# A change to a kernel

A Trainium2 kernel in raw Bass. Each change is traced through the code before it is run; then its result is given, and at the end why.

## The inputs

From the reference program:

~~~python
kernel_name = 'mk_dlrm_tower_d1_rec_r8_a0dd41'
~~~

The reference program's inputs, by name, type and shape:

~~~text
r_dense_t: float32 [2048, 256]
ids: int32 [2048, 26]
tbl_0: float32 [1000, 64]
tbl_1: float32 [1000, 64]
tbl_2: float32 [1250, 64]
tbl_3: float32 [1000, 64]
tbl_4: float32 [1250, 64]
tbl_5: float32 [125000, 64]
tbl_6: float32 [1250, 64]
tbl_7: float32 [1000, 64]
tbl_8: float32 [12500, 64]
tbl_9: float32 [1250, 64]
tbl_10: float32 [1000, 64]
tbl_11: float32 [1250, 64]
tbl_12: float32 [125000, 64]
tbl_13: float32 [1000, 64]
tbl_14: float32 [1000, 64]
tbl_15: float32 [1250, 64]
tbl_16: float32 [12500, 64]
tbl_17: float32 [125000, 64]
tbl_18: float32 [1000, 64]
tbl_19: float32 [12500, 64]
tbl_20: float32 [1250, 64]
tbl_21: float32 [1000, 64]
tbl_22: float32 [1000, 64]
tbl_23: float32 [1250, 64]
tbl_24: float32 [1000, 64]
tbl_25: float32 [1250, 64]
W_top1: float32 [768, 512]
b_top1: float32 [512]
W_top2: float32 [512, 256]
b_top2: float32 [256]
W_top3: float32 [256, 1]
L0_rec_Wd: float32 [128, 256]
L0_rec_gd: float32 [128]
L0_rec_bd: float32 [128]
L0_rec_Ws: float32 [128, 64]
L0_rec_gs: float32 [128]
L0_rec_bs: float32 [128]
L0_rec_Wsi: float32 [32, 26]
L0_rec_gsi: float32 [32]
L0_rec_bsi: float32 [32]
L0_rec_Wl: float32 [512, 528]
L0_rec_gl: float32 [512]
L0_rec_bl: float32 [512]
~~~

## The kernel

This version passes the check below. Parts that the changes do not touch are left out, as marked.

~~~python
from contextlib import ExitStack
import concourse.bass as bass
from concourse import mybir
F32 = mybir.dt.float32
I32 = mybir.dt.int32
F32R = mybir.dt.float32r
ALU = mybir.AluOpType
ACT = mybir.ActivationFunctionType
AX_X = mybir.AxisListType.X
P = 128
BATCH = 2048
N_TABLES = 26
D_SPARSE = 64
D_DENSE = 256
E = 128
PROJ = 32
MAXD = 512
DIMS_IN_USE = 384
TOP1 = 512
TOP2 = 256
EPS = 1e-5
TILES = BATCH // P
QUAD = 4
GROUPS = P // QUAD
CHUNKS = 8
GPC = GROUPS // CHUNKS
SLOTS = GPC * QUAD
ROWS = QUAD * N_TABLES
MIX_K = ROWS + 1
BLOCKS = P * N_TABLES // P // 2
ZCOLS = PROJ + 2
EXTRA = 66
CONST_ROW = 64
ZK = DIMS_IN_USE // P
DK = D_DENSE // P
BATCHES = [(0, 4), (4, 7), (7, 10), (10, 13)]
LAST_PAIR = TILES // 2 - 1
PAIR_Q = 8
PAIR_CHUNKS = 5
PAIR_PARTS = [(0, 16, 0, 0, 0), (16, 16, 0, 1, 0), (8, 16, 8, 2, 0), (24, 8, 8, 3, 0), (24, 8, 24, 3, 64),
              (16, 16, 16, 4, 0)]
ZQ = PAIR_CHUNKS + 1
PAIR_PARTS.append((0, PROJ, PROJ, PAIR_CHUNKS, 0))
ZS_PARTS = [(0, 3), (3, ZQ)]
ZS_DMAS = [QUAD * sum(lo <= cc < hi for _, _, _, cc, _ in PAIR_PARTS) for lo, hi in ZS_PARTS]
WL_STEPS = {0: (0, 1), 1: (2, 3), 2: (4, 5)}
TOP1_PAIRS = [(mo, kc) for mo in range(TOP1 // P) for kc in range(ZK + DK)]
TOP1_STEPS = {5: TOP1_PAIRS[:7], 6: TOP1_PAIRS[7:14], 7: TOP1_PAIRS[14:]}
def at_least(count):
    return max(count, 0) if isinstance(count, int) else count
def columns():
    at, where = 0, {}
    for name, n in (("gp", PAIR_CHUNKS), ("bp", PAIR_CHUNKS), ("gq", PAIR_CHUNKS), ("bq", PAIR_CHUNKS), ("share", PAIR_CHUNKS), ("gd", 1), ("bd", 1), ("gl", ZK), ("bl", ZK),
                    ("b1", TOP1 // P), ("b2", TOP2 // P), ("w3", TOP2 // P), ("gx", 1), ("bx", 1), ("one", 1)):
        where[name] = (at, at + n)
        at += n
    return where, at
def dlrm_tower(nc, rows, ids, row_offsets, dense, ws, mix, bs_row, gs_rows, wd, wl_pairs, wl_x, pick_p, pick_q, ident,
               cols, w1, w2, y):
    where, n_cols = columns()
    with ExitStack() as ctx:
        def sb(name, shape, dt=F32):
            return ctx.enter_context(nc.sbuf_tensor(name, shape, dt))
        def bank(name):
            return ctx.enter_context(nc.psum_tensor(name, [P, 512], F32))
        def sem(name):
            return ctx.enter_context(nc.semaphore(name))
        col = sb("col_sb", [P, n_cols])
        ident_sb = sb("ident_sb", [P, P])
# ... lines 70 to 79 left out
        gs_sb = sb("gs_sb", [ROWS, E])
# ... lines 81 to 94 left out
        w1_sb = sb("w1_sb", [P, ZK + DK, TOP1])
        w2_sb = sb("w2_sb", [P, TOP1 // P, TOP2])
        ones = sb("ones_sb", [P, 1])
        zero_one = sb("zero_one", [P, 2])
        eps = sb("eps_sb", [P, 1])
# ... lines 100 to 108 left out
        sd0 = sb("sd0_sb", [ROWS, 2, GPC])
        r0 = sb("r0_sb", [ROWS, 2, GPC])
        y0s = [sb(f"y0s{b}", [MIX_K, GPC, E]) for b in range(2)]
        y1sq = sb("y1sq", [P, SLOTS, PROJ])
        v1 = sb("v1_sb", [P, SLOTS])
        sd1 = sb("sd1_sb", [P, SLOTS])
# ... lines 115 to 126 left out
        o_mv = sb("o_mv", [P, 2])
        o_sd = sb("o_sd", [P, 1])
        o_r = sb("o_r", [P, 1])
        zn = sb("zn_sb", [P, DIMS_IN_USE])
        zs_hi = sb("zs_hi", [P, ZQ, P], F32R)
        zs_lo = sb("zs_lo", [P, ZQ, P], F32R)
        top_in = sb("top_in", [P, ZK + DK, P])
        h1 = sb("h1_sb", [P, TOP1 // P, P])
        h2 = sb("h2_sb", [P, TOP2 // P, P])
        y_rows = sb("y_rows", [1, TILES, P])
        p_emb = bank("p_emb")
        p_y0 = [bank(f"p_y0_{b}") for b in range(2)]
# ... lines 139 to 142 left out
        p_mlp = bank("p_mlp")
        def c(name, i=0, p0=0, p1=P):
            return col[p0:p1, where[name][0] + i:where[name][0] + i + 1]
        weights_in = sem("weights_in")
        late_weights_in = sem("late_weights_in")
        top_weights_in = sem("top_weights_in")
# ... lines 149 to 160 left out
        sd0_ready = sem("sd0_ready")
        r0_ready = sem("r0_ready")
        y0s_ready = sem("y0s_ready")
        y1_ready = sem("y1_ready")
        sq_ready = sem("sq_ready")
        v1_ready = sem("v1_ready")
        sd1_ready = sem("sd1_ready")
# ... lines 168 to 173 left out
        dense_m_in = sem("dense_m_in")
# ... lines 175 to 183 left out
        o_step = sem("o_step")
        o_sd_ready = sem("o_sd_ready")
        zn_ready = sem("zn_ready")
        z_tp = sem("z_tp")
        z_t_ready = sem("z_t_ready")
        top1_mm = sem("top1_mm")
        zs_hi_ready = sem("zs_hi_ready")
        zs_lo_ready = sem("zs_lo_ready")
        h1_ready = sem("h1_ready")
        top2_mm = sem("top2_mm")
        h2_ready = sem("h2_ready")
        top3_mm = sem("top3_mm")
        y_ready = sem("y_ready")
# ... lines 197 to 209 left out
        SMALL_LOADS, LATE_LOADS, TOP_LOADS = 9, 4, 2
        block = ctx.enter_context(nc.Block())
        def tile_no(it, b):
            return it * 2 + b
        def exists(t):
            return 0 <= t < TILES if isinstance(t, int) else True
        def is_chunk(s):
            return 0 <= s < TILES * CHUNKS if isinstance(s, int) else True
        def walk(engine, pair):
            pair(0)
            pair(1)
            with engine.Fori(2, LAST_PAIR) as it:
                pair(it)
            pair(LAST_PAIR)
            pair(LAST_PAIR + 1)
            pair(LAST_PAIR + 2)
        @block.sync
        def _(sp):
# ... lines 228 to 230 left out
            sp.dma_start(ws_sb[:], ws).then_inc(weights_in, 16)
            sp.dma_start(ident_sb[:], ident).then_inc(weights_in, 16)
            sp.dma_start(mix_sb[0:ROWS], mix).then_inc(weights_in, 16)
            sp.dma_start(wd_sb[:], wd).then_inc(weights_in, 16)
            sp.dma_start(dense_x[0][:], dense[0]).then_inc(dense_x_in[0], 16)
            sp.dma_start(col[:], cols).then_inc(weights_in, 16)
            sp.dma_start(gs_sb[:], gs_rows).then_inc(weights_in, 16)
            for b in range(2):
                sp.dma_start(y0s[b][ROWS:MIX_K], bs_row).then_inc(weights_in, 16)
            sp.dma_start(pick_p_sb[:], pick_p).then_inc(late_weights_in, 16)
            sp.dma_start(pick_q_sb[:], pick_q).then_inc(late_weights_in, 16)
            sp.dma_start(wlx_raw[:], wl_x).then_inc(late_weights_in, 16)
            sp.dma_start(wl_raw[:], wl_pairs).then_inc(late_weights_in, 16)
            sp.dma_start(w1_sb[:], w1).then_inc(top_weights_in, 16)
            sp.dma_start(w2_sb[:], w2).then_inc(top_weights_in, 16)
            sp.wait_ge(mix_sum_ready, 1)
            sp.dma_start(mix_sb[ROWS:MIX_K], mix_sum[:].rearrange("o (j p) -> o j p", j=QUAD)).then_inc(mix_sum_in, 16)
            def tile(it, b):
                t = tile_no(it, b)
                if exists(t - 2):
                    sp.wait_ge(top1_mm, at_least(t - 2))
                    sp.dma_start(top_in[:, ZK:ZK + DK, :], dense[t - 2]).then_inc(dense_m_in, 16)
                if exists(t + 1):
                    sp.wait_ge(x_mm, at_least(t))
# ... lines 255 to 267 left out
            def pair(it):
                for b in range(2):
                    tile(it, b)
            walk(sp, pair)
            sp.wait_ge(y_ready, TILES)
            sp.dma_start(y, y_rows[:]).then_inc(y_out, 16)
            sp.wait_ge(y_out, 16)
# ... lines 275 to 291 left out
            def pair(it):
                for b in range(2):
                    tile(it, b)
            walk(pool, pair)
        @block.tensor
        def _(pe):
            def embed_transposes(t, b, q):
                lo, hi = BATCHES[q]
                pe.wait_ge(emb_lo_ready, at_least(t * 4 + q))
                for i in range(lo, hi):
                    pe.wait_ge(rows_in[b][i], at_least((t - b) * 16 + 32))
                    last = nc.tensor.transpose(p_emb[:, (i - lo) * P:(i - lo + 1) * P],
                                               emb[b][:, i, :, :].rearrange("p h d -> p (h d)"), ident_sb[:])
                last.then_inc(emb_tp, 1)
            def x_matmul(t, b):
                pe.wait_ge(dense_x_in[b], at_least((t - b) * 8 + 16))
                if not isinstance(t, int) or t >= 3:
                    pe.wait_ge(zn_ready, t - 2)
                elif t > 0:
                    pe.wait_ge(wl_extra_ready, 1)
                for kc in range(DK):
                    last = nc.tensor.matmul(p_x, dense_x[b][:, kc, :], wd_sb[:, kc, :],
                                            start=kc == 0, stop=kc == DK - 1)
                last.then_inc(x_mm, 1)
            def fold_matmul():
                pe.wait_ge(late_weights_in, 16 * LATE_LOADS)
                pe.wait_ge(fold_ready, 1)
                pe.wait_ge(sx_ready, 1)
                for cc in range(PAIR_CHUNKS):
                    nc.tensor.matmul(p_out[0:EXTRA, :], fold_z[:, cc, :], wl_raw[:, cc, :], start=cc == 0, stop=False)
                nc.tensor.matmul(p_out[0:EXTRA, :], fold_x[:], wlx_raw[:], start=False, stop=True).then_inc(fold_mm, 1)
            def wl_matmul(t, k):
                if k == 0:
                    sums = min(t + 3, TILES) if isinstance(t, int) else t + 3
                    pe.wait_ge(sx_ready, sums)
                    pe.wait_ge(zs_lo_ready, at_least(2 * t + 1))
                    pe.wait_ge(zn_ready, at_least(t))
                    pe.wait_ge(wl_lo_ready, 1)
                if k == 1:
                    pe.wait_ge(zs_lo_ready, at_least(2 * t + 2))
                for cc in WL_STEPS[k]:
                    n = P if cc < PAIR_CHUNKS else EXTRA
                    for z, w in ((zs_hi, wl_hi), (zs_hi, wl_lo), (zs_lo, wl_hi)):
                        last = nc.tensor.matmul(p_out[:], z[0:n, cc, :], w[0:n, cc, :],
                                                start=cc == 0 and z is zs_hi and w is wl_hi,
                                                stop=cc == ZQ - 1 and z is zs_lo)
                if k == 2:
                    last.then_inc(out_mm, 1)
            def x_transpose(t):
                pe.wait_ge(xn_ready, t + 1)
                nc.tensor.transpose(p_x, xn[:], ident_sb[:]).then_inc(xt_tp, 1)
            def x_sum(t, b):
                pe.wait_ge(x_ready, t + 1)
                nc.tensor.matmul(p_out[CONST_ROW:CONST_ROW + 2, 0:P], zero_one[:], x_t[b][:],
                                 start=True, stop=True, tile_position=(0, CONST_ROW)).then_inc(sx_mm, 1)
            pe.wait_ge(centred, 2)
            nc.tensor.matmul(p_mlp[0:1, 0:P], ones[0:ROWS, :], mix_sb[0:ROWS].rearrange("r j p -> r (j p)"),
                             start=True, stop=True).then_inc(mix_sum_mm, 1)
            pe.wait_ge(weights_in, 16 * SMALL_LOADS)
            x_matmul(0, 0)
            x_transpose(0)
            x_sum(0, 0)
            embed_transposes(0, 0, 0)
            pe.wait_ge(mix_sum_in, 16)
            pe.wait_ge(ws_lo_ready, 1)
            def step(it, b, k):
                t = tile_no(it, b)
                s = t * CHUNKS + k
                if k % 2 == 1 and k < 7 and exists(t):
                    embed_transposes(t, b, (k + 1) // 2)
                if k == 7 and exists(t + 1):
                    embed_transposes(t + 1, 1 - b, 0)
                if is_chunk(s):
                    pe.wait_ge(emb_lo_ready, at_least(t * 4 + k // 2 + 1))
                    pe.wait_ge(y0s_ready, at_least(s - 1))
                    for g2 in range(2):
                        g = 2 * k + g2
                        for x, w in ((emb_hi, ws_hi), (emb_hi, ws_lo), (emb_lo, ws_hi)):
                            last = nc.tensor.matmul(p_y0[k % 2][0:ROWS, g2 * 256:(g2 + 1) * 256],
                                                    x[:, ROWS * g:ROWS * (g + 1)],
                                                    w[:].rearrange("p h e -> p (h e)"),
                                                    start=x is emb_hi and w is ws_hi, stop=x is emb_lo)
                    last.then_inc(y0_ready, 1)
                if is_chunk(s - 1):
                    m = (k - 1) % 2
                    pe.wait_ge(y0s_ready, at_least(s))
                    pe.wait_ge(n_ready, at_least(s - 2))
                    for g in range(GPC):
                        last = nc.tensor.matmul(p_y1[m][:, g * P:(g + 1) * P], y0s[m][:, g, :],
                                                mix_sb[:].rearrange("r j p -> r (j p)"), start=True, stop=True)
                    last.then_inc(y1_ready, 1)
                if is_chunk(s - 3):
                    m = (k - 3) % 2
                    pe.wait_ge(n_ready, at_least(s - 2))
                    pe.wait_ge(zt_ready, at_least(s - 3))
                    for g in range(GPC):
                        for j in range(QUAD):
                            slot = QUAD * g + j
                            last = nc.tensor.matmul(p_z[32 * j:32 * j + 32, g * ZCOLS:(g + 1) * ZCOLS],
                                                    nbuf[m][:, slot, 0:PROJ], nbuf[m][:, slot, :],
                                                    start=True, stop=True, tile_position=(0, 32 * j))
                    last.then_inc(z_ready, 1)
                if k < 3 and exists(t - 2):
                    wl_matmul(t - 2, k)
                if k == 3 and exists(t - 3):
                    pe.wait_ge(h1_ready, at_least(t - 2))
                    for mo in range(TOP2 // P):
                        for kc in range(TOP1 // P):
                            last = nc.tensor.matmul(p_mlp[:, mo * P:(mo + 1) * P], w2_sb[:, kc, mo * P:(mo + 1) * P],
                                                    h1[:, kc, :], start=kc == 0, stop=kc == TOP1 // P - 1)
                    last.then_inc(top2_mm, 1)
                if k == 4 and exists(t - 3):
                    pe.wait_ge(h2_ready, at_least(t - 2))
                    for kc in range(TOP2 // P):
                        last = nc.tensor.matmul(p_mlp[0:1, 0:P], c("w3", kc), h2[:, kc, :],
                                                start=kc == 0, stop=kc == TOP2 // P - 1)
                    last.then_inc(top3_mm, 1)
                if k == 4 and exists(t - 2):
                    pe.wait_ge(zn_ready, at_least(t - 1))
                    pe.wait_ge(y_ready, at_least(t - 2))
                    for kc in range(ZK):
                        last = nc.tensor.transpose(p_mlp[:, kc * P:(kc + 1) * P], zn[:, kc * P:(kc + 1) * P],
                                                   ident_sb[:])
                    last.then_inc(z_tp, 1)
                if k >= 5 and exists(t - 2):
                    if k == 5:
                        pe.wait_ge(z_t_ready, at_least(t - 1))
                        pe.wait_ge(dense_m_in, at_least((t - 1) * 16))
                        pe.wait_ge(top_weights_in, 16 * TOP_LOADS)
                    for mo, kc in TOP1_STEPS[k]:
                        last = nc.tensor.matmul(p_mlp[:, mo * P:(mo + 1) * P], w1_sb[:, kc, mo * P:(mo + 1) * P],
                                                top_in[:, kc, :], start=kc == 0, stop=kc == ZK + DK - 1)
                    if k == 7:
                        last.then_inc(top1_mm, 1)
                if k == 5 and exists(t + 1):
                    x_matmul(t + 1, 1 - b)
                if k == 6 and exists(t + 1):
                    x_transpose(t + 1)
                if k == 7 and exists(t + 1):
                    x_sum(t + 1, 1 - b)
                if k == 3 and isinstance(t, int) and t == 0:
                    fold_matmul()
            def pair(it):
                for b in range(2):
                    for k in range(CHUNKS):
                        step(it, b, k)
            walk(pe, pair)
        @block.scalar
        def _(act):
            def embed_copy(t, q):
                lo, hi = BATCHES[q]
                act.wait_ge(emb_tp, at_least(t * 4 + q + 1))
                act.wait_ge(y0_ready, at_least((t - 1) * CHUNKS + 2 * q + 3))
                nc.scalar.copy(emb_hi[:, lo * P:hi * P], p_emb[:, 0:(hi - lo) * P]).then_inc(emb_hi_ready, 1)
            def x_root(t):
                act.wait_ge(x_step, at_least(t * 3 + 2))
                nc.scalar.activation(x_sd[:], x_mv[:, 1:2], ACT.Sqrt, bias=eps[:]).then_inc(x_sd_ready, 1)
            def x_copy(t, b):
                act.wait_ge(xt_tp, at_least(t + 1))
                act.wait_ge(n_ready, at_least((t - 1) * CHUNKS))
                act.wait_ge(sx_mm, at_least(t - 1))
                nc.scalar.activation(x_t[b][:], p_x, ACT.Identity, scale=c("gd"),
                                     bias=c("bd")).then_inc(x_ready, 1)
            def x_sum_copy(t, b):
                act.wait_ge(sx_mm, t + 1)
                act.wait_ge(zs_lo_ready, at_least(2 * (t - 1)))
                nc.scalar.activation(zs[b][CONST_ROW:CONST_ROW + 2, ZQ - 1, :],
                                     p_out[CONST_ROW:CONST_ROW + 2, 0:P], ACT.Identity,
                                     bias=c("one", 0, CONST_ROW, CONST_ROW + 2)).then_inc(sx_ready, 1)
            act.wait_ge(constants_set, 1)
            act.wait_ge(weights_in, 16 * SMALL_LOADS)
            act.wait_ge(centred, 1)
            nc.scalar.copy(ws_hi[:], ws_sb[:]).then_inc(ws_hi_ready, 1)
            x_root(0)
            x_copy(0, 0)
            x_sum_copy(0, 0)
            embed_copy(0, 0)
            def prepare_weights(k):
                if k == 4:
                    act.wait_ge(fold_mm, 1)
                    nc.scalar.copy(wl_extra[:], p_out[0:EXTRA, :]).then_inc(wl_extra_ready, 1)
                    act.wait_ge(wl_scaled, 1)
                    act.wait_ge(wl_extra_ready, 1)
                    for cc in range(PAIR_CHUNKS):
                        nc.scalar.copy(wl_hi[:, cc, :], wl_raw[:, cc, :])
                    nc.scalar.copy(wl_hi[0:EXTRA, PAIR_CHUNKS, :], wl_extra[:]).then_inc(wl_hi_ready, 1)
            def step(it, b, k):
                t = tile_no(it, b)
                s = t * CHUNKS + k
                if k % 2 == 1 and k < 7 and exists(t):
                    embed_copy(t, (k + 1) // 2)
                if k == 7 and exists(t + 1):
                    embed_copy(t + 1, 0)
                if is_chunk(s - 2):
                    act.wait_ge(v1_ready, at_least(s - 1))
                    nc.scalar.activation(sd1[:], v1[:], ACT.Sqrt, bias=eps[:], scale=1.0 / PROJ
                                         ).then_inc(sd1_ready, 1)
                if is_chunk(s):
                    m = k % 2
                    act.wait_ge(y0_ready, at_least(s + 1))
                    for g in range(GPC):
                        last = nc.scalar.activation(y0sq[:, m, g, :], p_y0[m][0:ROWS, g * E:(g + 1) * E], ACT.Square,
                                                    accum_out=ss[:, m, g:g + 1])
                    last.then_inc(ss_ready, 1)
                    act.wait_ge(ss_ready, at_least(s + 1))
                    nc.scalar.activation(sd0[:, m, :], ss[:, m, :], ACT.Sqrt, bias=eps[0:ROWS], scale=1.0 / E
                                         ).then_inc(sd0_ready, 1)
                if is_chunk(s - 1):
                    m = (k - 1) % 2
                    act.wait_ge(y1_ready, at_least(s))
                    nc.scalar.activation(y1sq[:].rearrange("e s p -> e (s p)"), p_y1[m][:], ACT.Square
                                         ).then_inc(sq_ready, 1)
                if is_chunk(s - 3):
                    kz, bz = (k - 3) % CHUNKS, b if k >= 3 else 1 - b
                    act.wait_ge(z_ready, at_least(s - 2))
                    if kz == 0:
                        for part in range(2):
                            act.wait_ge(zs_in[b][part], at_least(it * (16 * ZS_DMAS[part])))
                    nc.scalar.copy(zt[bz][:, :, GPC * kz:GPC * (kz + 1)].rearrange("p q g -> p g q"),
                                   p_z[:, 0:GPC * ZCOLS].rearrange("p (g q) -> p g q", g=GPC)).then_inc(zt_ready, 1)
                if k == 0 and exists(t - 3):
                    act.wait_ge(top1_mm, at_least(t - 2))
                    for mo in range(TOP1 // P):
                        last = nc.scalar.activation(h1[:, mo, :], p_mlp[:, mo * P:(mo + 1) * P], ACT.Relu,
                                                    bias=c("b1", mo))
                    last.then_inc(h1_ready, 1)
                if k == 3 and exists(t - 2):
                    act.wait_ge(o_step, at_least((t - 2) * 3 + 2))
                    nc.scalar.activation(o_sd[:], o_mv[:, 1:2], ACT.Sqrt, bias=eps[:]).then_inc(o_sd_ready, 1)
                if k == 3 and exists(t - 3):
                    act.wait_ge(top2_mm, at_least(t - 2))
                    for mo in range(TOP2 // P):
                        last = nc.scalar.activation(h2[:, mo, :], p_mlp[:, mo * P:(mo + 1) * P], ACT.Relu,
                                                    bias=c("b2", mo))
                    last.then_inc(h2_ready, 1)
                if k == 4 and exists(t - 3):
                    act.wait_ge(top3_mm, at_least(t - 2))
                    nc.scalar.copy(y_rows[:, t - 3, :], p_mlp[0:1, 0:P]).then_inc(y_ready, 1)
                if k == 5 and exists(t + 1):
                    x_root(t + 1)
                if k == 4 and exists(t - 2):
                    act.wait_ge(z_tp, at_least(t - 1))
                    for kc in range(ZK):
                        last = nc.scalar.activation(top_in[:, kc, :], p_mlp[:, kc * P:(kc + 1) * P], ACT.Identity,
                                                    scale=c("gl", kc), bias=c("bl", kc))
                    last.then_inc(z_t_ready, 1)
                if k in (6, 7) and exists(t - 1):
                    part = k - 6
                    lo, hi = ZS_PARTS[part]
                    act.wait_ge(zs_in[1 - b][part], at_least((it + b) * (16 * ZS_DMAS[part])))
                    if part == 0:
                        act.wait_ge(out_mm, at_least(t - 1))
                    else:
                        act.wait_ge(sx_ready, at_least(t))
                    nc.scalar.copy(zs_hi[:, lo:hi, :], zs[1 - b][:, lo:hi, :]).then_inc(zs_hi_ready, 1)
                if k == 6 and exists(t + 1):
                    x_copy(t + 1, 1 - b)
                if k == 7 and exists(t + 1):
                    x_sum_copy(t + 1, 1 - b)
                if isinstance(t, int) and t == 0:
                    prepare_weights(k)
            def pair(it):
                for b in range(2):
                    for k in range(CHUNKS):
                        step(it, b, k)
            walk(act, pair)
        @block.vector
        def _(dve):
            def x_statistics(t):
                dve.wait_ge(x_mm, at_least(t + 1))
                nc.vector.bn_stats(x_stats[:], p_x).then_inc(x_step, 1)
                dve.wait_ge(x_step, at_least(t * 3 + 1))
                nc.vector.memset(gate_dve[:], 0.0)
                nc.vector.bn_aggr(x_mv[:], x_stats[:]).then_inc(x_step, 1)
            def x_norm(t):
                dve.wait_ge(x_sd_ready, at_least(t + 1))
                nc.vector.reciprocal(x_r[:], x_sd[:]).then_inc(x_step, 1)
                dve.wait_ge(x_step, at_least(t * 3 + 3))
                dve.wait_ge(xt_tp, at_least(t))
                nc.vector.tensor_scalar(xn[:], p_x, x_mv[:, 0:1], x_r[:], ALU.subtract, ALU.mult
                                        ).then_inc(xn_ready, 1)
            def out_statistics(t):
                dve.wait_ge(out_mm, at_least(t + 1))
                nc.vector.bn_stats(o_stats[:], p_out[:]).then_inc(o_step, 1)
                dve.wait_ge(o_step, at_least(t * 3 + 1))
                nc.vector.memset(gate_dve[:], 0.0)
                nc.vector.bn_aggr(o_mv[:], o_stats[:]).then_inc(o_step, 1)
            def out_norm(t):
                dve.wait_ge(o_sd_ready, at_least(t + 1))
                nc.vector.reciprocal(o_r[:], o_sd[:]).then_inc(o_step, 1)
                dve.wait_ge(o_step, at_least(t * 3 + 3))
                nc.vector.tensor_scalar(zn[:], p_out[:, 0:DIMS_IN_USE], o_mv[:, 0:1], o_r[:],
                                        ALU.subtract, ALU.mult).then_inc(zn_ready, 1)
            def embed_rest(t, q):
                lo, hi = BATCHES[q]
                dve.wait_ge(emb_hi_ready, at_least(t * 4 + q + 1))
                nc.vector.tensor_tensor(emb_lo[:, lo * P:hi * P], p_emb[:, 0:(hi - lo) * P],
                                        emb_hi[:, lo * P:hi * P].bitcast(F32), ALU.subtract).then_inc(emb_lo_ready, 1)
            def indices(b):
                nc.vector.tensor_tensor(idx[:, b, :], ids_raw[:, b, :], offs[:], ALU.add).then_inc(idx_ready, 1)
# ... lines 592 to 607 left out
            nc.vector.reduce_sum(ws_mean[:], ws_sb[:], axis=AX_X).then_inc(mean_step, 1)
            nc.vector.reduce_sum(mix_mean[:], mix_sb[0:ROWS], axis=AX_X).then_inc(mean_step, 1)
            dve.wait_ge(mean_step, 2)
            nc.vector.tensor_scalar(ws_mean[:], ws_mean[:], 1.0 / E, None, ALU.mult).then_inc(mean_step, 1)
            nc.vector.tensor_scalar(mix_mean[:], mix_mean[:], 1.0 / PROJ, None, ALU.mult).then_inc(mean_step, 1)
            dve.wait_ge(mean_step, 4)
            nc.vector.tensor_tensor(ws_sb[:], ws_sb[:], ws_mean[:].unsqueeze(2).to_broadcast([P, 2, E]),
                                    ALU.subtract).then_inc(centred, 1)
            nc.vector.tensor_tensor(mix_sb[0:ROWS], mix_sb[0:ROWS],
                                    mix_mean[:].unsqueeze(2).to_broadcast([ROWS, QUAD, PROJ]),
                                    ALU.subtract).then_inc(centred, 1)
            dve.wait_ge(ws_hi_ready, 1)
            nc.vector.tensor_tensor(ws_lo[:], ws_sb[:], ws_hi[:].bitcast(F32), ALU.subtract).then_inc(ws_lo_ready, 1)
            dve.wait_ge(mix_sum_mm, 1)
            nc.vector.tensor_copy(mix_sum[:], p_mlp[0:1, 0:P]).then_inc(mix_sum_ready, 1)
            x_statistics(0)
            x_norm(0)
            embed_rest(0, 0)
            def prepare_weights(k):
                share = col[:, where["share"][0]:where["share"][1]]
                gq = col[:, where["gq"][0]:where["gq"][1]]
                bq = col[:, where["bq"][0]:where["bq"][1]]
                if k == 2:
                    nc.vector.tensor_tensor(gain_p[:], col[:, where["gp"][0]:where["gp"][1]], share, ALU.mult
                                            ).then_inc(fold_step, 1)
                    nc.vector.tensor_tensor(offset_p[:], col[:, where["bp"][0]:where["bp"][1]], share, ALU.mult
                                            ).then_inc(fold_step, 1)
                    dve.wait_ge(fold_step, 2)
                    nc.vector.tensor_tensor(pair_gain[:], gain_p[:], gq, ALU.mult).then_inc(fold_step, 1)
                    nc.vector.tensor_tensor(sum_p[:], gain_p[:], bq, ALU.mult).then_inc(fold_step, 1)
                    nc.vector.tensor_tensor(sum_q[:], offset_p[:], gq, ALU.mult).then_inc(fold_step, 1)
                    nc.vector.tensor_tensor(sum_pq[:], offset_p[:], bq, ALU.mult).then_inc(fold_step, 1)
                    dve.wait_ge(fold_step, 6)
                    dve.wait_ge(late_weights_in, 16 * LATE_LOADS)
                    for cc in range(PAIR_CHUNKS):
                        nc.vector.tensor_scalar(fold_z[:, cc, 1:2 * PROJ:2], pick_p_sb[:, cc, :], sum_p[:, cc:cc + 1],
                                                None, ALU.mult).then_inc(fold_step, 1)
                        nc.vector.tensor_scalar(fold_z[:, cc, CONST_ROW:CONST_ROW + 1], sum_pq[:, cc:cc + 1],
                                                float(E), None, ALU.mult).then_inc(fold_step, 1)
                    dve.wait_ge(fold_step, 6 + 2 * PAIR_CHUNKS)
                    for cc in range(PAIR_CHUNKS):
                        nc.vector.scalar_tensor_tensor(fold_z[:, cc, 1:2 * PROJ:2], pick_q_sb[:, cc, :],
                                                       sum_q[:, cc:cc + 1], fold_z[:, cc, 1:2 * PROJ:2],
                                                       ALU.mult, ALU.add)
                    nc.vector.tensor_scalar(fold_x[:, 0:2 * PROJ:2], ident_sb[0:PROJ, 0:PROJ], c("gx", 0, 0, PROJ),
                                            None, ALU.mult)
                    nc.vector.tensor_copy(fold_x[:, CONST_ROW + 1:EXTRA], c("bx", 0, 0, PROJ)).then_inc(fold_ready, 1)
                if k == 4:
                    dve.wait_ge(fold_mm, 1)
                    for cc in range(PAIR_CHUNKS):
                        last = nc.vector.tensor_scalar(wl_raw[:, cc, :], wl_raw[:, cc, :], pair_gain[:, cc:cc + 1],
                                                       None, ALU.mult)
                    last.then_inc(wl_scaled, 1)
                    dve.wait_ge(wl_scaled, 1)
                    dve.wait_ge(wl_hi_ready, 1)
                    for cc in range(PAIR_CHUNKS):
                        nc.vector.tensor_tensor(wl_lo[:, cc, :], wl_raw[:, cc, :], wl_hi[:, cc, :].bitcast(F32),
                                                ALU.subtract)
                    nc.vector.tensor_tensor(wl_lo[0:EXTRA, PAIR_CHUNKS, :], wl_extra[:],
                                            wl_hi[0:EXTRA, PAIR_CHUNKS, :].bitcast(F32), ALU.subtract
                                            ).then_inc(wl_lo_ready, 1)
            def step(it, b, k):
                t = tile_no(it, b)
                s = t * CHUNKS + k
                if is_chunk(s - 2):
                    m = k % 2
                    kn, bn = (k - 2) % CHUNKS, b if k >= 2 else 1 - b
                    dve.wait_ge(z_ready, at_least(s - 3))
                    if kn == 0:
                        dve.wait_ge(x_ready, at_least(t + 1))
                    nc.vector.tensor_copy(
                        nbuf[m][:, :, PROJ].rearrange("e (g j) -> e g j", j=QUAD),
                        x_t[bn][:].rearrange("e (j g) -> e g j", j=QUAD)[:, GPC * kn:GPC * (kn + 1), :])
                    dve.wait_ge(sd1_ready, at_least(s - 1))
                    nc.vector.reciprocal(r1[:], sd1[:]).then_inc(r1_ready, 1)
                    dve.wait_ge(r1_ready, at_least(s - 1))
                    nc.vector.tensor_tensor(nbuf[m][:, :, 0:PROJ],
                                            p_y1[m][:].rearrange("e (s p) -> e s p", p=PROJ),
                                            r1[:].unsqueeze(2).to_broadcast([P, SLOTS, PROJ]), ALU.mult
                                            ).then_inc(n_ready, 1)
                if k % 2 == 1 and k < 7 and exists(t):
                    embed_rest(t, (k + 1) // 2)
                if k == 7 and exists(t + 1):
                    embed_rest(t + 1, 0)
                if k == 4 and exists(t - 2):
                    out_norm(t - 2)
                if k == 6 and exists(t + 1):
                    x_norm(t + 1)
                if is_chunk(s):
                    m = k % 2
                    dve.wait_ge(sd0_ready, at_least(s + 1))
                    nc.vector.reciprocal(r0[:, m, :], sd0[:, m, :]).then_inc(r0_ready, 1)
                    dve.wait_ge(r0_ready, at_least(s + 1))
                    dve.wait_ge(y1_ready, at_least(s - 1))
                    for g in range(GPC):
                        last = nc.vector.scalar_tensor_tensor(y0s[m][0:ROWS, g, :], p_y0[m][0:ROWS, g * E:(g + 1) * E],
                                                              r0[:, m, g:g + 1], gs_sb[:], ALU.mult, ALU.mult)
                    last.then_inc(y0s_ready, 1)
                if is_chunk(s - 1):
                    dve.wait_ge(sq_ready, at_least(s))
                    nc.vector.reduce_sum(v1[:], y1sq[:], axis=AX_X).then_inc(v1_ready, 1)
                if k == 5 and exists(t + 1):
                    x_statistics(t + 1)
                if k == 6 and exists(t + 2):
                    dve.wait_ge(ids_in[b], at_least((it + 2) * 16))
                    dve.wait_ge(emb_tp, at_least(t * 4 + 4))
                    indices(b)
                if k == 3 and exists(t - 2):
                    out_statistics(t - 2)
                if k in (6, 7) and exists(t - 1):
                    part = k - 6
                    lo, hi = ZS_PARTS[part]
                    dve.wait_ge(zs_hi_ready, at_least(2 * (t - 1) + part + 1))
                    nc.vector.tensor_tensor(zs_lo[:, lo:hi, :], zs[1 - b][:, lo:hi, :],
                                            zs_hi[:, lo:hi, :].bitcast(F32), ALU.subtract).then_inc(zs_lo_ready, 1)
                if isinstance(t, int) and t == 0:
                    prepare_weights(k)
            def pair(it):
                for b in range(2):
                    for k in range(CHUNKS):
                        step(it, b, k)
            walk(dve, pair)
def lay_out(inputs):
# ... lines 731 to 734 left out
    flat = np.arange(2 * BLOCKS * P).reshape(2 * BLOCKS, P).T
    q = np.arange(PROJ)
    w = {k: a["L0_rec_" + k] for k in ("Wd", "gd", "bd", "Ws", "gs", "bs", "Wsi", "gsi", "bsi", "Wl", "gl", "bl")}
    out = {
# ... lines 739 to 752 left out
    out["bs_row"] = np.tile(w["bs"], GPC).reshape(1, GPC, E)
    out["gs_rows"] = np.tile(w["gs"], (ROWS, 1))
# ... lines 755 to 772 left out
    out["cols"] = np.concatenate([
# ... lines 774 to 776 left out
        np.tile(w["gsi"], QUAD)[:, None], np.tile(w["bsi"], QUAD)[:, None],
        np.eye(P, dtype=np.float32)[:, CONST_ROW:CONST_ROW + 1]], axis=1)
# ... lines 779 to 782 left out
def kernel(**inputs):
# ... lines 784 to 788 left out
    for name, a in lay_out(inputs).items():
        arrays[f"in_{name}"] = a
        args[name] = nc.dram_tensor(f"in_{name}", a.shape, mybir.dt.from_np(a.dtype), kind="ExternalInput").ap()
    y = nc.dram_tensor("out_y", (1, TILES, P), F32, kind="ExternalOutput").ap()
# ... lines 793 to 797 left out
~~~

## The check

Each version is built for the chip and then run in the instruction-level simulator with its race detector on. The run must end, and the outputs must be finite and agree with the reference within bounds. A version can fail by a data race, a semaphore race, a deadlock, NaN or inf, wrong values, a read of memory that it has not written, or a refusal by the build. The simulator fills memory that was never written with NaN and refuses most reads of bytes that still belong to an earlier tile.

## Change 1, to the kernel above

~~~diff
--- before.py
+++ after.py
@@ -361,6 +361,13 @@
                     embed_transposes(t, b, (k + 1) // 2)
                 if k == 7 and exists(t + 1):
                     embed_transposes(t + 1, 1 - b, 0)
+                if k == 5 and exists(t - 2):
+                    pe.wait_ge(zn_ready, at_least(t - 1))
+                    pe.wait_ge(y_ready, at_least(t - 2))
+                    for kc in range(ZK):
+                        last = nc.tensor.transpose(p_mlp[:, kc * P:(kc + 1) * P], zn[:, kc * P:(kc + 1) * P],
+                                                   ident_sb[:])
+                    last.then_inc(z_tp, 1)
                 if is_chunk(s):
                     pe.wait_ge(emb_lo_ready, at_least(t * 4 + k // 2 + 1))
                     pe.wait_ge(y0s_ready, at_least(s - 1))
@@ -372,6 +379,39 @@
                                                     w[:].rearrange("p h e -> p (h e)"),
                                                     start=x is emb_hi and w is ws_hi, stop=x is emb_lo)
                     last.then_inc(y0_ready, 1)
+                if k < 3 and exists(t - 2):
+                    wl_matmul(t - 2, k)
+                if k == 3 and exists(t - 3):
+                    pe.wait_ge(h1_ready, at_least(t - 2))
+                    for mo in range(TOP2 // P):
+                        for kc in range(TOP1 // P):
+                            last = nc.tensor.matmul(p_mlp[:, mo * P:(mo + 1) * P], w2_sb[:, kc, mo * P:(mo + 1) * P],
+                                                    h1[:, kc, :], start=kc == 0, stop=kc == TOP1 // P - 1)
+                    last.then_inc(top2_mm, 1)
+                if k == 4 and exists(t - 3):
+                    pe.wait_ge(h2_ready, at_least(t - 2))
+                    for kc in range(TOP2 // P):
+                        last = nc.tensor.matmul(p_mlp[0:1, 0:P], c("w3", kc), h2[:, kc, :],
+                                                start=kc == 0, stop=kc == TOP2 // P - 1)
+                    last.then_inc(top3_mm, 1)
+                if k >= 5 and exists(t - 2):
+                    if k == 5:
+                        pe.wait_ge(z_t_ready, at_least(t - 1))
+                        pe.wait_ge(dense_m_in, at_least((t - 1) * 16))
+                        pe.wait_ge(top_weights_in, 16 * TOP_LOADS)
+                    for mo, kc in TOP1_STEPS[k]:
+                        last = nc.tensor.matmul(p_mlp[:, mo * P:(mo + 1) * P], w1_sb[:, kc, mo * P:(mo + 1) * P],
+                                                top_in[:, kc, :], start=kc == 0, stop=kc == ZK + DK - 1)
+                    if k == 7:
+                        last.then_inc(top1_mm, 1)
+                if k == 4 and exists(t + 1):
+                    x_matmul(t + 1, 1 - b)
+                if k == 6 and exists(t + 1):
+                    x_transpose(t + 1)
+                if k == 7 and exists(t + 1):
+                    x_sum(t + 1, 1 - b)
+                if k == 3 and isinstance(t, int) and t == 0:
+                    fold_matmul()
                 if is_chunk(s - 1):
                     m = (k - 1) % 2
                     pe.wait_ge(y0s_ready, at_least(s))
@@ -391,46 +431,6 @@
                                                     nbuf[m][:, slot, 0:PROJ], nbuf[m][:, slot, :],
                                                     start=True, stop=True, tile_position=(0, 32 * j))
                     last.then_inc(z_ready, 1)
-                if k < 3 and exists(t - 2):
-                    wl_matmul(t - 2, k)
-                if k == 3 and exists(t - 3):
-                    pe.wait_ge(h1_ready, at_least(t - 2))
-                    for mo in range(TOP2 // P):
-                        for kc in range(TOP1 // P):
-                            last = nc.tensor.matmul(p_mlp[:, mo * P:(mo + 1) * P], w2_sb[:, kc, mo * P:(mo + 1) * P],
-                                                    h1[:, kc, :], start=kc == 0, stop=kc == TOP1 // P - 1)
-                    last.then_inc(top2_mm, 1)
-                if k == 4 and exists(t - 3):
-                    pe.wait_ge(h2_ready, at_least(t - 2))
-                    for kc in range(TOP2 // P):
-                        last = nc.tensor.matmul(p_mlp[0:1, 0:P], c("w3", kc), h2[:, kc, :],
-                                                start=kc == 0, stop=kc == TOP2 // P - 1)
-                    last.then_inc(top3_mm, 1)
-                if k == 4 and exists(t - 2):
-                    pe.wait_ge(zn_ready, at_least(t - 1))
-                    pe.wait_ge(y_ready, at_least(t - 2))
-                    for kc in range(ZK):
-                        last = nc.tensor.transpose(p_mlp[:, kc * P:(kc + 1) * P], zn[:, kc * P:(kc + 1) * P],
-                                                   ident_sb[:])
-                    last.then_inc(z_tp, 1)
-                if k >= 5 and exists(t - 2):
-                    if k == 5:
-                        pe.wait_ge(z_t_ready, at_least(t - 1))
-                        pe.wait_ge(dense_m_in, at_least((t - 1) * 16))
-                        pe.wait_ge(top_weights_in, 16 * TOP_LOADS)
-                    for mo, kc in TOP1_STEPS[k]:
-                        last = nc.tensor.matmul(p_mlp[:, mo * P:(mo + 1) * P], w1_sb[:, kc, mo * P:(mo + 1) * P],
-                                                top_in[:, kc, :], start=kc == 0, stop=kc == ZK + DK - 1)
-                    if k == 7:
-                        last.then_inc(top1_mm, 1)
-                if k == 5 and exists(t + 1):
-                    x_matmul(t + 1, 1 - b)
-                if k == 6 and exists(t + 1):
-                    x_transpose(t + 1)
-                if k == 7 and exists(t + 1):
-                    x_sum(t + 1, 1 - b)
-                if k == 3 and isinstance(t, int) and t == 0:
-                    fold_matmul()
             def pair(it):
                 for b in range(2):
                     for k in range(CHUNKS):
@@ -464,7 +464,6 @@
             nc.scalar.copy(ws_hi[:], ws_sb[:]).then_inc(ws_hi_ready, 1)
             x_root(0)
             x_copy(0, 0)
-            x_sum_copy(0, 0)
             embed_copy(0, 0)
             def prepare_weights(k):
                 if k == 4:
@@ -482,10 +481,6 @@
                     embed_copy(t, (k + 1) // 2)
                 if k == 7 and exists(t + 1):
                     embed_copy(t + 1, 0)
-                if is_chunk(s - 2):
-                    act.wait_ge(v1_ready, at_least(s - 1))
-                    nc.scalar.activation(sd1[:], v1[:], ACT.Sqrt, bias=eps[:], scale=1.0 / PROJ
-                                         ).then_inc(sd1_ready, 1)
                 if is_chunk(s):
                     m = k % 2
                     act.wait_ge(y0_ready, at_least(s + 1))
@@ -496,6 +491,23 @@
                     act.wait_ge(ss_ready, at_least(s + 1))
                     nc.scalar.activation(sd0[:, m, :], ss[:, m, :], ACT.Sqrt, bias=eps[0:ROWS], scale=1.0 / E
                                          ).then_inc(sd0_ready, 1)
+                if k == 5 and exists(t - 2):
+                    act.wait_ge(z_tp, at_least(t - 1))
+                    for kc in range(ZK):
+                        last = nc.scalar.activation(top_in[:, kc, :], p_mlp[:, kc * P:(kc + 1) * P], ACT.Identity,
+                                                    scale=c("gl", kc), bias=c("bl", kc))
+                    last.then_inc(z_t_ready, 1)
+                if is_chunk(s - 2):
+                    act.wait_ge(v1_ready, at_least(s - 1))
+                    nc.scalar.activation(sd1[:], v1[:], ACT.Sqrt, bias=eps[:], scale=1.0 / PROJ
+                                         ).then_inc(sd1_ready, 1)
+                if k == 5 and exists(t + 1):
+                    x_root(t + 1)
+                if k == 3 and exists(t - 2):
+                    act.wait_ge(o_step, at_least((t - 2) * 3 + 2))
+                    nc.scalar.activation(o_sd[:], o_mv[:, 1:2], ACT.Sqrt, bias=eps[:]).then_inc(o_sd_ready, 1)
+                if k == 0 and exists(t):
+                    x_sum_copy(t, b)
                 if is_chunk(s - 1):
                     m = (k - 1) % 2
                     act.wait_ge(y1_ready, at_least(s))
@@ -515,9 +527,6 @@
                         last = nc.scalar.activation(h1[:, mo, :], p_mlp[:, mo * P:(mo + 1) * P], ACT.Relu,
                                                     bias=c("b1", mo))
                     last.then_inc(h1_ready, 1)
-                if k == 3 and exists(t - 2):
-                    act.wait_ge(o_step, at_least((t - 2) * 3 + 2))
-                    nc.scalar.activation(o_sd[:], o_mv[:, 1:2], ACT.Sqrt, bias=eps[:]).then_inc(o_sd_ready, 1)
                 if k == 3 and exists(t - 3):
                     act.wait_ge(top2_mm, at_least(t - 2))
                     for mo in range(TOP2 // P):
@@ -527,14 +536,6 @@
                 if k == 4 and exists(t - 3):
                     act.wait_ge(top3_mm, at_least(t - 2))
                     nc.scalar.copy(y_rows[:, t - 3, :], p_mlp[0:1, 0:P]).then_inc(y_ready, 1)
-                if k == 5 and exists(t + 1):
-                    x_root(t + 1)
-                if k == 4 and exists(t - 2):
-                    act.wait_ge(z_tp, at_least(t - 1))
-                    for kc in range(ZK):
-                        last = nc.scalar.activation(top_in[:, kc, :], p_mlp[:, kc * P:(kc + 1) * P], ACT.Identity,
-                                                    scale=c("gl", kc), bias=c("bl", kc))
-                    last.then_inc(z_t_ready, 1)
                 if k in (6, 7) and exists(t - 1):
                     part = k - 6
                     lo, hi = ZS_PARTS[part]
@@ -546,8 +547,6 @@
                     nc.scalar.copy(zs_hi[:, lo:hi, :], zs[1 - b][:, lo:hi, :]).then_inc(zs_hi_ready, 1)
                 if k == 6 and exists(t + 1):
                     x_copy(t + 1, 1 - b)
-                if k == 7 and exists(t + 1):
-                    x_sum_copy(t + 1, 1 - b)
                 if isinstance(t, int) and t == 0:
                     prepare_weights(k)
             def pair(it):
@@ -669,6 +668,24 @@
             def step(it, b, k):
                 t = tile_no(it, b)
                 s = t * CHUNKS + k
+                if k % 2 == 1 and k < 7 and exists(t):
+                    embed_rest(t, (k + 1) // 2)
+                if k == 7 and exists(t + 1):
+                    embed_rest(t + 1, 0)
+                if k == 3 and exists(t - 2):
+                    out_statistics(t - 2)
+                if k == 5 and exists(t + 1):
+                    x_statistics(t + 1)
+                if is_chunk(s):
+                    m = k % 2
+                    dve.wait_ge(sd0_ready, at_least(s + 1))
+                    nc.vector.reciprocal(r0[:, m, :], sd0[:, m, :]).then_inc(r0_ready, 1)
+                    dve.wait_ge(r0_ready, at_least(s + 1))
+                    dve.wait_ge(y1_ready, at_least(s - 1))
+                    for g in range(GPC):
+                        last = nc.vector.scalar_tensor_tensor(y0s[m][0:ROWS, g, :], p_y0[m][0:ROWS, g * E:(g + 1) * E],
+                                                              r0[:, m, g:g + 1], gs_sb[:], ALU.mult, ALU.mult)
+                    last.then_inc(y0s_ready, 1)
                 if is_chunk(s - 2):
                     m = k % 2
                     kn, bn = (k - 2) % CHUNKS, b if k >= 2 else 1 - b
@@ -685,35 +702,17 @@
                                             p_y1[m][:].rearrange("e (s p) -> e s p", p=PROJ),
                                             r1[:].unsqueeze(2).to_broadcast([P, SLOTS, PROJ]), ALU.mult
                                             ).then_inc(n_ready, 1)
-                if k % 2 == 1 and k < 7 and exists(t):
-                    embed_rest(t, (k + 1) // 2)
-                if k == 7 and exists(t + 1):
-                    embed_rest(t + 1, 0)
-                if k == 4 and exists(t - 2):
-                    out_norm(t - 2)
-                if k == 6 and exists(t + 1):
-                    x_norm(t + 1)
-                if is_chunk(s):
-                    m = k % 2
-                    dve.wait_ge(sd0_ready, at_least(s + 1))
-                    nc.vector.reciprocal(r0[:, m, :], sd0[:, m, :]).then_inc(r0_ready, 1)
-                    dve.wait_ge(r0_ready, at_least(s + 1))
-                    dve.wait_ge(y1_ready, at_least(s - 1))
-                    for g in range(GPC):
-                        last = nc.vector.scalar_tensor_tensor(y0s[m][0:ROWS, g, :], p_y0[m][0:ROWS, g * E:(g + 1) * E],
-                                                              r0[:, m, g:g + 1], gs_sb[:], ALU.mult, ALU.mult)
-                    last.then_inc(y0s_ready, 1)
                 if is_chunk(s - 1):
                     dve.wait_ge(sq_ready, at_least(s))
                     nc.vector.reduce_sum(v1[:], y1sq[:], axis=AX_X).then_inc(v1_ready, 1)
+                if k == 3 and exists(t - 2):
+                    out_norm(t - 2)
                 if k == 5 and exists(t + 1):
-                    x_statistics(t + 1)
+                    x_norm(t + 1)
                 if k == 6 and exists(t + 2):
                     dve.wait_ge(ids_in[b], at_least((it + 2) * 16))
                     dve.wait_ge(emb_tp, at_least(t * 4 + 4))
                     indices(b)
-                if k == 3 and exists(t - 2):
-                    out_statistics(t - 2)
                 if k in (6, 7) and exists(t - 1):
                     part = k - 6
                     lo, hi = ZS_PARTS[part]
~~~

### Trace

1. The diff, hunk by hunk.
 - PE, k==5: z transposes (`p_mlp`, `zn`, `z_tp`) move from the end of step 4 to before the y0 matmuls.
 - PE, after the y0 matmuls: `wl_matmul`, top2, top3, top1, `x_matmul`, `x_transpose`, `x_sum` and `fold_matmul` now precede the `p_y1` and `p_z` blocks. `x_matmul` goes from k==5 to k==4.
 - PE, end of step: the old copies go.
 - ACT prologue: `x_sum_copy(0, 0)` goes.
 - ACT step: the sd1 root moves behind the sd0 root. The `top_in` copies move from k==4 to k==5. `x_root` and `o_sd` move before the `y1sq` block. `x_sum_copy(t, b)` sits at k==0 instead of k==7 for t+1.
 - DVE step: `embed_rest`, `out_statistics`, `x_statistics` and the y0s block move before the nbuf block. `out_norm` is at k==3 and `x_norm` at k==5, both after the v1 reduction.

2. PE z transposes. They wait `zn_ready >= t-1` and `y_ready >= t-2`. In tile 2, k==5, these are 1 and 0. DVE `out_norm(0)` now ends DVE step 3 of tile 2, so `zn_ready` is 1 without help from PE step 5. The next PE wait, `z_t_ready >= 1`, is met by ACT step 5. Before that ACT needs `y0_ready >= s+1`, which PE issues between the transposes and the top1 block, and `z_tp >= 1`. No cycle here.

3. `x_sum_copy` in ACT step 0. At t = 0 it waits `sx_mm >= 1`, from `x_sum(0, 0)` in the PE prologue, whose `x_ready >= 1` comes from `x_copy(0, 0)`, still in the ACT prologue. Its other wait, `zs_lo_ready >= at_least(-2)`, is 0. `sx_ready` becomes 1 in ACT step 0. In tile 2, PE `wl_matmul(0, 0)` waits `sx_ready >= 3`. `x_sum_copy(2)` gives it in ACT step 0 of that tile, behind only `y0_ready >= s+1`, which PE issued earlier in the step, and `v1_ready >= s-1`, from DVE's previous step. It closes for tile 2.
 Does anything overwrite `p_out[64:66, 0:128]` before the tile 0 copy? The next printed write there is `fold_matmul`, which waits `sx_ready >= 1`, so the late copy is ordered.

4. PE steps 0 to 3 of tile 0, by hand.
 - Step 0: y0 chunk 0, `y0_ready` 1. There is no chunk -1.
 - Step 1: y0 chunk 1, then `y0s_ready >= 1`, y1 chunk 0, `y1_ready` 1.
 - Step 2: y0 chunk 2, y1 chunk 1, `y1_ready` 2.
 - Step 3: y0 chunk 3, then `fold_matmul` before y1 chunk 2. It waits `fold_ready >= 1`, set at the end of DVE step 2. Can DVE finish step 2 with PE held in step 3? DVE needs `sd0_ready >= 3`, `y1_ready >= 1`, `sd1_ready >= 1` and `sq_ready >= 2`. ACT step 2 supplies the last after `y1_ready >= 2`, which PE reached in its step 2. The late weights are plain loads on the sync queue. So `fold_mm` becomes 1, then y1 chunk 2 makes `y1_ready` 3, then z chunk 0.

5. DVE order in these steps. In step 2, y0s chunk 2 writes `y0s[0]` after `y1_ready >= 1`, so the chunk 0 reader has finished. The nbuf block then waits `sd1_ready >= 1`. ACT issues that root after sd0 of chunk 2, and its input `v1_ready >= 1` comes from DVE step 1. The v1 reduction follows `sd1_ready`, so the root has read the old v1. ACT's `y1sq` write follows `v1_ready >= s-1`, so the previous reduction has read it. `p_y1` reuse still has `n_ready >= s-2`. These handshakes survive the reorder.

6. PE step 4 of tile 0, t = 0, s = 4. The order is now y0 chunk 4 (`y0_ready` 5), `x_matmul(1, 1)`, y1 chunk 3. For t = 1 the function takes `elif t > 0: pe.wait_ge(wl_extra_ready, 1)`. Who increments it, and what must that engine pass first?
 - The printed increment is `nc.scalar.copy(wl_extra[:], p_out[0:EXTRA, :]).then_inc(wl_extra_ready, 1)`, in ACT `prepare_weights` under k == 4. Its call still ends the ACT step.
 - ACT step 4 runs y0sq chunk 4 (`y0_ready >= 5`, met), sd0, and the sd1 root (`v1_ready >= 3`, from DVE step 3, which needs `sq_ready >= 3` and thus `y1_ready` 3, met).
 - ACT then reaches `if is_chunk(s - 1)`, chunk 3, with `act.wait_ge(y1_ready, at_least(s))`, that is `y1_ready >= 4`.
 - `y1_ready` is 3. The fourth increment belongs to PE's y1 chunk 3 block, now behind `x_matmul(1, 1)` in PE program order.

7. Can the cycle of step 6 be avoided? PE waits for `wl_extra_ready` 1, ACT waits for `y1_ready` 4. Each wait stands ahead of the other's increment in its own stream. The Trainium skill (PSUM page) gives ScalarE a strict FIFO queue. The tensor engine page allows only LDWEIGHTS to be pulled ahead, while matmuls stay in program order, so y1 chunk 3 cannot overtake `x_matmul`. DVE increments neither semaphore. It stalls at `sq_ready >= 4` in its step 4, before its own `prepare_weights(4)`. In the earlier code `x_matmul(1, 1)` stood in PE step 5 after y1 chunk 4. PE step 4 therefore gave `y1_ready` 4 and ACT could reach the copy. Moving both the index (5 to 4) and the position closed the loop. Pair 0 is unrolled with integer t, so this branch is certain.

8. Remaining places, briefly. `p_x` is defined in omitted lines. The `zn_ready` and `wl_extra_ready` waits suggest it overlaps `p_out`, but the cycle needs only the semaphores. DVE `x_norm(1)` at k==5 needs `x_sd_ready >= 2`, from ACT `x_root(1)`, placed before ACT's y1 wait, so it would progress. Its `xt_tp >= 1` is from the prologue. All of this lies past tile 0 step 4. No new operand, shape or allocation appears, so engine legality and space do not change.

9. Weighing. No unordered access was found in the traced prologue and steps 0 to 3. The fault met first is the circular wait in tile 0, step 4, on every schedule: PE on `wl_extra_ready >= 1`, ACT on `y1_ready >= 4`. The forecast is a hang, with DVE and the sync tail stuck behind it.

Verdict before the run: it deadlocks (chance of passing: 2 in 100).

### Result

The version deadlocked.

~~~text
DeadlockException: Deadlock detected!
simulate(): machine quiescent with 22 timeline(s) still parked — deadlock:
  core 0 I-1191: parked on SemWait { wait: SyncWait { sync_type: semaphore, id: 191, ant_name: Some("wl_extra_ready"), wait_mode: sem_ge_imm, wait_value: Some(1), wait_reg: None }, receive_overhead_ns: 29 }
  core 0 I-4127: parked on SemWait { wait: SyncWait { sync_type: semaphore, id: 144, ant_name: Some("y1_ready"), wait_mode: sem_ge_imm, wait_value: Some(4), wait_reg: None }, receive_overhead_ns: 8 }
  core 0 I-5537: parked on SemWait { wait: SyncWait { sync_type: semaphore, id: 145, ant_name: Some("sq_ready"), wait_mode: sem_ge_imm, wait_value: Some(4), wait_reg: None }, receive_overhead_ns: 7 }
[cut]
~~~

## Trying a fix

Step 6 of the trace already found this cycle: PE is parked on `wl_extra_ready` 1 and ACT on `y1_ready` 4, in tile 0, step 4. The third line, `sq_ready` 4, is DVE behind ACT. The list is cut. The repair must issue the `wl_extra` copy before ACT's `y1_ready` wait.

~~~diff
--- before.py
+++ after.py
@@ -467,7 +467,8 @@
             embed_copy(0, 0)
             def prepare_weights(k):
-                if k == 4:
+                if k == 3:
                     act.wait_ge(fold_mm, 1)
                     nc.scalar.copy(wl_extra[:], p_out[0:EXTRA, :]).then_inc(wl_extra_ready, 1)
+                if k == 4:
                     act.wait_ge(wl_scaled, 1)
                     act.wait_ge(wl_extra_ready, 1)
~~~

`fold_mm` comes from PE step 3, so ACT step 3 can end with the copy, and `x_matmul(1, 1)` still follows that read of `p_out`. The `wl_scaled` half stays at step 4, because DVE sets it only after `sq_ready` 4. All other counts are unchanged. The risk is a later wait or race of the large reorder that this hang hid; the printed handshakes of later tiles appear to close, but the left-out DMA waits are unseen. Chance of passing: 85 in 100.

The patched version passed the check.

The pass confirms that the circular wait is gone. It was not run on a chip. The patch cures the fault and gives up nothing of the change; scalar step 3 of tile 0 merely gains a wait on `fold_mm`. "The repair must issue the `wl_extra` copy before ACT's `y1_ready` wait" is too strong: `x_matmul` placed behind both the `p_y1` and the `p_z` block would break the cycle too (not run). Between the two it would not: scalar step 4 waits `z_ready >= 2` before `prepare_weights(4)`, and that increment comes from the `p_z` block.

## Why change 1 failed

The deciding rule comes from the code's program order: an engine parked on a wait issues none of its later increments, so two engines never move when each waits for an increment that only the other issues, behind its own wait. Before the change, `x_matmul(1, 1)` closed tensor step 5, after the y1 blocks of steps 4 and 5, so the scalar engine could finish step 4. The in-order queues mean that a chip would hang too (not run).

The trace in hindsight. The forecast cause was the real one. Steps 6 and 7 decided it, and they hold.

Step 2 is false where it calls `z_t_ready >= 1` "the next PE wait" after the transposes. In tile 2, step 5, the y0 block comes between and waits `emb_lo_ready >= 11` and `y0s_ready >= 20`. Vector step 3 of that tile gives both, so its conclusion stands.

Step 3 is false where it says that `x_sum_copy(2)` is "behind only `y0_ready >= s+1`" and `v1_ready >= s-1`. It also follows `ss_ready >= 17`, and waits `sx_mm >= 3` and `zs_lo_ready >= 2`. The first comes from its own step, the second from tensor step 7 of tile 1, the third from vector step 7 of tile 1, so its conclusion stands.

Step 8's remark that `p_x` may overlap `p_out` is a guess on left-out lines. The patched version's pass supports the late `x_sum_copy` and the reordered handshakes in the simulator only.

To carry over. When a block with a wait moves ahead of another block on an in-order queue, list the increments now behind it and check whether the engine that must satisfy the wait needs one of them first. Run the unrolled first tile with real counts, since waits on one-time preparation can first bind there.
